# A change to a kernel

A Trainium2 kernel in raw Bass. Each change is traced through the code before it is run; then its result is given, and at the end why.

## The inputs

From the reference program:

~~~python
kernel_name = 'mk_conv_seq_d2_conv_nhwc384_r4_b78b17'
~~~

The reference program's inputs, by name, type and shape:

~~~text
x: float32 [32, 56, 56, 96]
L0_conv_qkv_w: float32 [96, 288]
L0_conv_qkv_b: float32 [288]
L0_conv_proj_w: float32 [96, 96]
L0_conv_proj_b: float32 [96]
L0_conv_tau: float32 [12]
L0_conv_meta_w1: float32 [2, 96]
L0_conv_meta_b1: float32 [96]
L0_conv_meta_w2: float32 [96, 12]
L0_conv_meta_b2: float32 [12]
L0_conv_norm1_g: float32 [96]
L0_conv_norm1_b: float32 [96]
L0_conv_fc1_w: float32 [96, 384]
L0_conv_fc1_b: float32 [384]
L0_conv_fc2_w: float32 [384, 96]
L0_conv_fc2_b: float32 [96]
L0_conv_norm2_g: float32 [96]
L0_conv_norm2_b: float32 [96]
L1_conv_g1: float32 [96]
L1_conv_b1: float32 [96]
L1_conv_w_qkv: float32 [96, 288]
L1_conv_b_qkv: float32 [288]
L1_conv_w_proj: float32 [96, 96]
L1_conv_b_proj: float32 [96]
L1_conv_g2: float32 [96]
L1_conv_b2: float32 [96]
L1_conv_w_fc1: float32 [96, 384]
L1_conv_b_fc1: float32 [384]
L1_conv_w_fc2: float32 [384, 96]
L1_conv_b_fc2: float32 [96]
~~~

## The kernel

This version passes the check below. Parts that the changes do not touch are left out, as marked.

~~~python
from contextlib import ExitStack
import numpy as np
import concourse.bass as bass
from concourse import mybir
F32 = mybir.dt.float32
ALU = mybir.AluOpType
ACT = mybir.ActivationFunctionType
AX = mybir.AxisListType
IMAGES, SIDE, DIM, HIDDEN = 32, 56, 96, 384
PAIRS = 4
WINDOWS = 2 * PAIRS
HALF = 64
CHUNKS = HIDDEN // 128
# ... lines 14 to 19 stand in the diff
    cosine = True
    score_banks = 2
    score_parts = [(0, 0, 4, 0, 0), (1, 0, 2, 0, 196), (1, 2, 2, 1, 0), (2, 0, 4, 1, 98)]
class Plain:
    name, win, heads, shift, eps = "plain", 8, 6, 0, 1e-6
    groups = IMAGES * (SIDE // 8) * (SIDE // 8) // WINDOWS
    cosine = False
    score_banks = 1
    score_parts = [(0, 0, 2, 0, 0), (1, 0, 2, 0, 128), (2, 0, 2, 0, 256)]
STEPS = {
    "setup_zeroed": "buffers cleared", "setup_loaded": "weights in SBUF", "setup_vector": "vector engine's set-up steps",
    "setup_products": "tensor engine's set-up steps", "setup_scalar": "scalar engine's set-up steps",
    "setup_hidden": "a part of the bias network's hidden layer is in PSUM",
    "x_loaded_even": "windows of an even group are in x_in", "x_loaded_odd": "windows of an odd group are in x_in",
    "x2_stored_even": "an even group's result is in DRAM", "x2_stored_odd": "an odd group's result is in DRAM",
    "stats": "partial moments of x_in", "moments": "mean and variance of x_in", "var_eps": "variance + epsilon",
    "rstd": "its power -1/2", "x_norm": "normalised input", "x_res": "input + constant row",
    "x_turned": "input is feature-major in psT", "xT": "... and in SBUF",
    "q_made": "queries in dense bank 0", "k_made": "keys in dense bank 1",
    "q_read": "dense bank 0 read", "k_read": "dense bank 1 read",
    "qk_sq": "squares of queries and keys", "norms_made": "squared norms in the dense banks",
    "sq_norm": "squared norms with their floor in SBUF", "log_norm": "their logarithm", "inv_norm": "1 / norm",
    "q_band": "queries, one copy to a band, other bands zero", "k_hat": "keys ready to be spread over heads",
    "k_heads": "keys spread over heads, for one pair", "v_made": "values in dense bank 0", "v_heads": "... and in SBUF",
# ... lines 44 to 71 left out
def before(group, slot, lag):
    while slot < lag:
        group, slot = group - 1, slot + PAIRS
    return group, slot - lag
def exists(group, groups):
    return not isinstance(group, int) or 0 <= group < groups
# ... lines 78 to 85 left out
def block_program(nc, cfg, src, dst, par, const, psum):
    win, heads, groups = cfg.win, cfg.heads, cfg.groups
    WIN = win * win
    NT = WINDOWS * WIN
    NTP = NT + 16
    D = DIM // heads
    J = 32 // D
    HP = heads // 2
    SC = heads * WIN
    cosine = cfg.cosine
# ... lines 96 to 99 left out
    with ctx:
        def sb(name, shape):
            return ctx.enter_context(nc.sbuf_tensor(f"{cfg.name}_{name}", shape, F32))
        did = {name: ctx.enter_context(nc.semaphore(f"{cfg.name}_{name}")) for name in STEPS}
        if not cosine:
            did.update(q_read=did["q_band"], k_read=did["k_hat"], score_read0=did["shifted"],
                       proj_read=did["x1"], fc2_read=did["x2"])
        def upto(group, index=0, per=1):
            return count_for(group, index, per, groups)
# ... lines 109 to 111 left out
        psM = psum["dense"]
        psO = psum["mixed"]
        ident = sb("ident", [128, 128])
        w_qkv = sb("w_qkv", [128, 3 * DIM])
        b_qk = sb("b_qk", [DIM, 2])
        w_proj = sb("w_proj", [DIM + 1, DIM])
        w_fc1 = sb("w_fc1", [DIM, HIDDEN])
        b_fc1 = sb("b_fc1", [128, CHUNKS])
# ... lines 120 to 138 left out
        x_in = sb("x_in", [128, 2, PAIRS, DIM])
        x_res = sb("x_res", [128, 4, PAIRS, DIM])
        xT = sb("xT", [128, 2, NTP])
        q_band = sb("q_band", [128, 2, BANDS, NTP])
        k_hat = sb("k_hat", [DIM, NT])
        k_heads = sb("k_heads", [128, 2, WINDOWS, J * WIN])
        v_heads = sb("v_heads", [128, 2, PAIRS, HP, 2, 2, D])
# ... lines 146 to 148 left out
        probT = sb("probT", [128, 2, HP * 128])
        total = sb("total", [128, PAIRS, heads])
        inv_total = sb("inv_total", [128, PAIRS, heads])
        mixed = sb("mixed", [128, PAIRS, DIM])
        mixedT = sb("mixedT", [DIM + 1, NTP])
        x1 = sb("x1", [128, PAIRS, DIM])
        x1_res = sb("x1_res", [128, 4, PAIRS, DIM])
        x1T = sb("x1T", [DIM, NT])
        hid = sb("hid", [128, CHUNKS, NTP])
        x2 = sb("x2", [128, 2, PAIRS, DIM])
        if cosine:
            qk = sb("qk", [DIM, 2, NT])
            qk_sq = sb("qk_sq", [DIM, 2, NT])
# ... lines 162 to 167 left out
            y_ln = sb("y_ln", [128, PAIRS, DIM])
# ... lines 169 to 174 left out
        else:
            stats = sb("stats", [128, PAIRS, 6])
            moments = sb("moments", [128, PAIRS, 2])
            var_eps = sb("var_eps", [128, PAIRS])
            rstd = sb("rstd", [128, PAIRS])
            x_norm = sb("x_norm", [128, PAIRS, DIM])
            stats2 = sb("stats2", [128, PAIRS, 6])
            moments2 = sb("moments2", [128, PAIRS, 2])
            var_eps2 = sb("var_eps2", [128, PAIRS])
            rstd2 = sb("rstd2", [128, PAIRS])
            x1_norm = sb("x1_norm", [128, PAIRS, DIM])
# ... lines 186 to 188 left out
        with setup:
            if cosine:
# ... lines 191 to 193 left out
                meta_b1 = setup.enter_context(nc.sbuf_tensor("meta_b1", [DIM, 1], F32))
# ... lines 195 to 232 left out
            with nc.Block() as block:
# ... lines 234 to 239 left out
                def _(pool):
                    nc.gpsimd.memset(w_qkv[:, :], 0.0).then_inc(s_zero, 1)
# ... lines 242 to 338 left out
                if cosine:
                    @block.scalar
                    def _(act):
                        act.wait_ge(s_par, 16 * len(loads))
                        done = 0
                        for order in range(2):
                            cols = WIN * WIN
                            for a in range(0, cols, 480):
# ... lines 347 to 349 left out
                                nc.scalar.activation(hidden[:, order, a:b], psM[0:DIM, 1, 0:b - a], ACT.Relu,
                                                     bias=meta_b1[:, :]).then_inc(s_act, 1)
# ... lines 352 to 358 left out
        def swin_windows(image, wy, tile, move):
            rows = bass.ds(image * SIDE + cfg.shift + win * wy, win) if wy < 7 else None
            for p in range(PAIRS):
                for half in range(2):
                    at = half * HALF
# ... lines 364 to 381 left out
        with nc.Block() as block:
# ... lines 383 to 385 left out
            def _(sp):
                src_rows = src.rearrange("b h w c -> (b h) w c")
                dst_rows = dst.rearrange("b h w c -> (b h) w c")
                def may_load(n):
                    sp.wait_ge(did["x_res"], upto(n - 2))
                    sp.wait_ge(did["x_turned" if cosine else "x_norm"], upto(n - 2))
# ... lines 392 to 410 left out
                else:
# ... lines 412 to 414 left out
                    def load(n, parity):
                        may_load(n)
                        for p in range(PAIRS):
                            rows, cols = place(n, p)
                            sp.dma_start(x_in[:, parity, p, :], src_rows[rows, cols, :]).then_inc(s_load[parity], 16)
# ... lines 420 to 437 left out
            def _(pe):
                def body(g, r):
                    turn, make, out1, out2, mlp, fin = g + 2, g + 1, g - 1, g - 2, g - 3, g - 4
                    qk_of = turn if cosine else make
                    def use_after_norms(bank):
                        if cosine:
                            pe.wait_ge(did["sq_norm"], upto(make))
                        elif bank == 0:
                            pe.wait_ge(did["q_read"], upto(g))
                        else:
                            pe.wait_ge(did["k_read"], upto(g))
                    for slot in range(PAIRS):
                        if exists(g, groups):
                            pe.wait_ge(did["q_band"], upto(g))
                            pe.wait_ge(did["k_heads"], upto(g, slot, PAIRS))
                            ug, us = before(g, slot, 1 if SB == 2 else 2)
                            for bank in range(SB):
                                pe.wait_ge(did[f"score_read{bank}"], upto(ug, us, PAIRS))
                                for band, j0, nj, at_bank, col in cfg.score_parts:
                                    if at_bank != bank:
                                        continue
                                    for half in range(2):
                                        w = 2 * slot + half
                                        last = nc.tensor.matmul(
                                            psS[half * HALF:half * HALF + HALF, bank if SB == 2 else slot % 2,
                                                col:col + nj * WIN],
                                            q_band[:, r % 2, band, w * WIN:w * WIN + HALF],
                                            k_heads[:, r % 2, w, j0 * WIN:(j0 + nj) * WIN], start=True, stop=True)
                                last.then_inc(did[f"scored{bank}"], 1)
# ... lines 467 to 473 stand in the diff
                                last = nc.tensor.matmul(psM[at:at + HALF, 0, p * DIM:(p + 1) * DIM],
                                                        mixedT[0:rows, w * WIN:w * WIN + HALF],
                                                        w_proj[0:rows, :], start=True, stop=True)
                            last.then_inc(did["proj_made"], 1)
                        if slot == 0 and exists(fin, groups):
                            pe.wait_ge(did["hid"], upto(fin, 2, CHUNKS))
                            use_after_norms(1)
                            for p in range(PAIRS):
                                for c in range(CHUNKS):
                                    for half in range(2):
                                        first = (2 * p + half) * WIN
                                        last = nc.tensor.matmul(
                                            psM[half * HALF:(half + 1) * HALF, 1, p * DIM:(p + 1) * DIM],
# ... lines 487 to 492 stand in the diff
                            else:
                                pe.wait_ge(did["x_norm"], upto(turn))
                            pe.wait_ge(did["x1T"], upto(mlp))
                            pe.wait_ge(did["mixedT"], upto(out2))
                            pe.wait_ge(did["xT"], upto(make))
                            for p in range(PAIRS):
# ... lines 499 to 510 stand in the diff
                            pe.wait_ge(did["xT"], upto(turn))
                            for p in range(PAIRS):
                                last = nc.tensor.transpose(psT[0:DIM, p * 128:(p + 1) * 128], mixed[:, p, :], ident[:, :])
                            last.then_inc(did["mixed_turned"], 1)
                        if slot == 2 and exists(qk_of, groups):
# ... lines 516 to 530 stand in the diff
                            pe.wait_ge(did["xT"], upto(turn))
                            for p in range(PAIRS):
                                rows = x1[:, p, :] if cosine else x1_norm[:, p, :]
                                last = nc.tensor.transpose(psT[0:DIM, p * 128:(p + 1) * 128], rows, ident[:, :])
                            last.then_inc(did["x1_turned"], 1)
                        if slot == 3 and cosine and exists(turn, groups):
                            pe.wait_ge(did["qk_sq"], upto(turn))
                            pe.wait_ge(did["q_read"], upto(turn))
                            pe.wait_ge(did["k_read"], upto(turn))
                            for n in range(2):
# ... lines 541 to 561 stand in the diff
                            use_after_norms(0)
                            for w in range(WINDOWS):
                                for odd in range(2):
                                    cols = w_qkv[:, 2 * DIM:3 * DIM].rearrange("c (h o d) -> c h o d", o=2, d=D)[:, :, odd, :]
                                    out = psM[odd * HALF:(odd + 1) * HALF, 0, 0:WINDOWS * HP * D]\
                                        .rearrange("r (p h v d) -> r p h v d", p=PAIRS, h=HP, v=2)[:, w // 2, :, w % 2, :]
                                    last = nc.tensor.matmul(out, xT[:, (r + 1) % 2, w * WIN:w * WIN + HALF], cols,
# ... lines 569 to 580 stand in the diff
                            pe.wait_ge(did["prob"], upto(tg, ts, PAIRS))
                            rg, rs = before(tg, ts, 1 if HP > 3 else 2)
                            pe.wait_ge(did["probT"], upto(rg, rs, PAIRS))
                            for hp in range(HP):
                                bank = hp // 3 if HP > 3 else ts % 2
                                last = nc.tensor.transpose(psP[:, bank, hp % 3 * 128:hp % 3 * 128 + 128],
# ... lines 587 to 597 stand in the diff
                            act.wait_ge(did["prob_turned"], upto(tg, ts, PAIRS))
                            fg, fs = before(tg, ts, 2)
                            act.wait_ge(did["mixed_made"], upto(fg, fs, PAIRS))
                            if HP > 3:
                                frm = psP[:, :, 0:384]
                                to = probT[:, ts % 2, :].rearrange("p (b q) -> p b q", b=2)
                            else:
# ... lines 605 to 610 stand in the diff
                            fg, fs = before(eg, es, 2)
                            act.wait_ge(did["prob_turned"], upto(fg, fs, PAIRS))
                            act.wait_ge(did["total"], upto(fg, fs, PAIRS))
                            nc.scalar.activation(prob[:, es % 2, :, 0:WIN],
                                                 score[:, es % 2, :].rearrange("p (h k) -> p h k", k=WIN),
                                                 ACT.Exp).then_inc(did["prob"], 1)
                        if slot == 0 and cosine:
                            if exists(make, groups):
                                act.wait_ge(did["sq_norm"], upto(make))
                                nc.scalar.activation(sq_norm[:, :, :], sq_norm[:, :, :], ACT.Ln).then_inc(did["log_norm"], 1)
                                act.wait_ge(did["log_norm"], upto(make))
                                nc.scalar.activation(sq_norm[:, :, :], sq_norm[:, :, :], ACT.Exp,
                                                     scale=-0.5).then_inc(did["inv_norm"], 1)
                            if exists(out2, groups):
                                act.wait_ge(did["proj_made"], upto(out2))
                                act.wait_ge(did["y_ln"], upto(mlp))
                                act.wait_ge(did["y_var"], upto(mlp))
                                made = psM[:, 0, 0:PAIRS * DIM]
                                nc.scalar.activation(y[:, :, :].rearrange("p n c -> p (n c)"), made, ACT.Copy)
# ... lines 630 to 635 stand in the diff
                                act.wait_ge(did["k_made"], upto(g))
                                nc.scalar.activation(xT[0:DIM, r % 2, 0:NT].rearrange("p (w t) -> p w t", t=WIN),
                                                     windows_of(psT[0:DIM, :], WIN), ACT.Copy).then_inc(did["xT"], 1)
                            if cosine and exists(fin, groups):
                                act.wait_ge(did["fc2_read"], upto(fin))
# ... lines 641 to 646 stand in the diff
                                for odd in range(2):
                                    rows = slice(odd * HALF, (odd + 1) * HALF)
                                    last = nc.scalar.activation(
# ... lines 650 to 664 stand in the diff
                                act.wait_ge(did["proj_made"], upto(out2))
                                nc.scalar.activation(mixedT[0:DIM, 0:NT].rearrange("p (w t) -> p w t", t=WIN),
                                                     windows_of(psT[0:DIM, :], WIN), ACT.Copy).then_inc(did["mixedT"], 1)
                            if not cosine and exists(make, groups):
                                act.wait_ge(did["k_made"], upto(make))
                                act.wait_ge(did["k_heads"], upto(g, PAIRS - 1, PAIRS))
                                nc.scalar.activation(k_hat[:, :], psM[0:DIM, 1, 0:NT], ACT.Identity,
# ... lines 672 to 678 stand in the diff
                                act.wait_ge(did["x1_turned"], upto(out2))
                                act.wait_ge(did["fc1_made"], upto(mlp, 2, CHUNKS))
                                nc.scalar.activation(x1T[:, :].rearrange("p (w t) -> p w t", t=WIN),
                                                     windows_of(psT[0:DIM, :], WIN), ACT.Copy).then_inc(did["x1T"], 1)
                run_groups(act, groups, body)
            @block.vector
            def _(dve):
                def body(g, r):
                    turn, make, out1, out2, mlp, fin = g + 2, g + 1, g - 1, g - 2, g - 3, g - 4
                    for slot in range(PAIRS):
                        if slot == 1 and not cosine and exists(out2, groups):
                            dve.wait_ge(did["moments2"], upto(mlp))
                            dve.wait_ge(did["x1"], upto(out2))
                            for p in range(PAIRS):
                                last = nc.vector.bn_stats(stats2[:, p, :], x1[:, p, :])
                            last.then_inc(did["stats2"], 1)
                            dve.wait_ge(did["stats2"], upto(out2))
                            dve.wait_ge(did["var_eps2"], upto(mlp))
                        if slot == 3 and not cosine and exists(g + 3, groups):
                            dve.wait_ge(s_load[(r + 1) % 2], moved(g + 3, (r + 1) % 2))
                            for p in range(PAIRS):
                                last = nc.vector.bn_stats(stats[:, p, :], x_in[:, (r + 1) % 2, p, :])
                            last.then_inc(did["stats"], 1)
                            dve.wait_ge(did["stats"], upto(g + 3))
                            dve.wait_ge(did["x_norm"], upto(turn))
                        if exists(g, groups):
# ... lines 705 to 708 left out
                            if cosine:
                                for bank in range(SB):
# ... lines 711 to 713 left out
                                    nc.vector.tensor_tensor(score[:, half, cols], psS[:, bank, 0:SBC],
                                                            kind.rearrange("p o n -> p (o n)"), ALU.add)\
# ... lines 716 to 718 left out
                            else:
# ... lines 720 to 723 left out
                                nc.vector.tensor_tensor(heads_view, from_psum, bcast(top[:, half, :], 2, WIN),
                                                        ALU.subtract).then_inc(did["shifted"], 1)
                        if slot == 1 and not cosine and exists(out2, groups):
                            for p in range(PAIRS):
                                last = nc.vector.bn_aggr(moments2[:, p, :], stats2[:, p, :])
                            last.then_inc(did["moments2"], 1)
                        if slot == 3 and not cosine and exists(g + 3, groups):
                            for p in range(PAIRS):
                                last = nc.vector.bn_aggr(moments[:, p, :], stats[:, p, :])
                            last.then_inc(did["moments"], 1)
                        tg, ts = before(g, slot, 1)
                        if exists(tg, groups):
# ... lines 736 to 741 stand in the diff
                            if cosine:
                                dve.wait_ge(did["z_ln"], upto(g - 5))
                                dve.wait_ge(did["z_sq"], upto(g - 5))
                                nc.vector.tensor_tensor(z[:, :, :], out_of, bcast(row_fc2[:, :], 1, PAIRS),
                                                        ALU.add).then_inc(did["fc2_read"], 1)
                            else:
                                dve.wait_ge(did["x1_res"], upto(fin))
                                dve.wait_ge(s_store[r % 2], moved(fin - 2, r % 2))
                                nc.vector.tensor_tensor(x2[:, r % 2], out_of, x1_res[:, r % 4],
                                                        ALU.add).then_inc(did["x2"], 1)
                        if slot == 0 and not cosine and exists(out2, groups):
                            dve.wait_ge(did["proj_made"], upto(out2))
                            dve.wait_ge(did["x_res"], upto(out2))
                            dve.wait_ge(did["x1_norm"], upto(mlp))
                            dve.wait_ge(did["x1_res"], upto(mlp))
# ... lines 757 to 769 stand in the diff
                                dve.wait_ge(did["scored1"], upto(g - 1, PAIRS - 1, PAIRS))
                                dve.wait_ge(did["k_heads"], upto(g, PAIRS - 1, PAIRS))
                                nc.vector.tensor_tensor(k_hat[:, :], qk[:, 1, :], sq_norm[:, 1, :], ALU.mult)\
                                    .then_inc(did["k_hat"], 1)
                                for band in range(BANDS):
                                    rows = slice(32 * band, 32 * band + 32)
                                    last = nc.vector.tensor_tensor(q_band[rows, (r + 1) % 2, band, 0:NT], qk[rows, 0, :],
                                                                   sq_norm[rows, 0, :], ALU.mult)
                                last.then_inc(did["q_band"], 1)
                            if exists(out2, groups):
                                dve.wait_ge(did["proj_read"], upto(out2))
                                dve.wait_ge(did["y_eps"], upto(mlp))
                                nc.vector.tensor_reduce(y_var[:, :], y_sq[:, :, :], AX.X, ALU.add).then_inc(did["y_var"], 1)
                            if exists(fin, groups):
                                dve.wait_ge(did["z_sq"], upto(fin))
# ... lines 785 to 797 stand in the diff
                                for p in range(PAIRS):
# ... lines 799 to 805 stand in the diff
                                for band in range(BANDS):
                                    rows = slice(32 * band, 32 * band + 32)
# ... lines 808 to 820 stand in the diff
                                dve.wait_ge(did["q_band"], upto(make))
                                nc.vector.tensor_scalar(sq_norm[:, :, :], psM[0:DIM, :, 0:NT], 1e-6, None,
                                                        ALU.max).then_inc(did["sq_norm"], 1)
                            if exists(fin, groups):
                                dve.wait_ge(did["z_rstd"], upto(fin))
                                dve.wait_ge(did["x2"], upto(g - 5))
                                for p in range(PAIRS):
                                    last = nc.vector.scalar_tensor_tensor(z_ln[:, p, :], z[:, p, :], z_rstd[:, p:p + 1],
                                                                          gain2[:, :], ALU.mult, ALU.mult)
                                last.then_inc(did["z_ln"], 1)
                        mg, ms = before(g, slot, 2)
                        if ms % 2 == 1 and exists(mg, groups):
                            dve.wait_ge(did["total"], upto(mg, ms, PAIRS))
                            dve.wait_ge(did["mixed"], upto(mg - 1, ms // 2, 2))
                            nc.vector.reciprocal(inv_total[:, ms - 1:ms + 1, :], total[:, ms - 1:ms + 1, :])\
                                .then_inc(did["inv_total"], 1)
                            dve.wait_ge(did["inv_total"], upto(mg, ms // 2, 2))
                            dve.wait_ge(did["mixed_made"], upto(mg, ms, PAIRS))
                            dve.wait_ge(did["mixed_turned"], upto(mg - 1))
                            for half in range(2):
                                rows = slice(half * HALF, (half + 1) * HALF)
                                made = psO[rows, 0:4 * DIM].rearrange("r (n v o d) -> r n v o d", v=2, o=2, d=D)[:, :, half]
                                inv = inv_total[rows, ms - 1:ms + 1, :].rearrange("r p (h o) -> r (p h) o", o=2)
                                out = mixed[rows, ms - 1:ms + 1, :].rearrange("r p (h o d) -> r (p h) o d", o=2, d=D)
                                last = nc.vector.tensor_tensor(out, made, bcast(inv, 3, D), ALU.mult)
                            last.then_inc(did["mixed"], 1)
                run_groups(dve, groups, body)
            @block.gpsimd
            def _(pool):
                def body(g, r):
                    turn, make, out1, out2, mlp, fin = g + 2, g + 1, g - 1, g - 2, g - 3, g - 4
                    for slot in range(PAIRS):
# ... lines 853 to 858 left out
                        if slot == 0 and exists(make, groups):
                            pool.wait_ge(s_load[(r + 1) % 2], moved(make, (r + 1) % 2))
                            pool.wait_ge(did["x1"], upto(mlp))
                            nc.gpsimd.tensor_tensor(x_res[:, (r + 1) % 4], x_in[:, (r + 1) % 2],
                                                    bcast(res_row1[:, :], 1, PAIRS), ALU.add).then_inc(did["x_res"], 1)
                        if slot == 0 and cosine and exists(g - 5, groups):
                            pool.wait_ge(did["z_ln"], upto(g - 5))
                            pool.wait_ge(did["x1_res"], upto(g - 5))
# ... lines 867 to 869 left out
                        if slot == 1 and exists(out2, groups):
                            if cosine:
                                pool.wait_ge(did["y_var"], upto(out2))
                                pool.wait_ge(did["y_rstd"], upto(mlp))
                                nc.gpsimd.tensor_tensor(y_eps[:, :], y_var[:, :], epsilon[:, :], ALU.add)\
                                    .then_inc(did["y_eps"], 1)
                                pool.wait_ge(did["y_eps"], upto(out2))
                                pool.wait_ge(did["y_ln"], upto(mlp))
                                nc.gpsimd.tensor_tensor(y_rstd[:, :], y_eps[:, :], half_power[:, :], ALU.pow)\
                                    .then_inc(did["y_rstd"], 1)
                            else:
                                pool.wait_ge(did["moments2"], upto(out2))
                                pool.wait_ge(did["rstd2"], upto(mlp))
                                nc.gpsimd.tensor_tensor(var_eps2[:, :], moments2[:, :, 1], epsilon[:, :], ALU.add)\
                                    .then_inc(did["var_eps2"], 1)
                                pool.wait_ge(did["var_eps2"], upto(out2))
                                pool.wait_ge(did["x1_norm"], upto(mlp))
                                nc.gpsimd.tensor_tensor(rstd2[:, :], var_eps2[:, :], half_power[:, :], ALU.pow)\
                                    .then_inc(did["rstd2"], 1)
                                pool.wait_ge(did["x2"], upto(g - 6))
                                pool.wait_ge(did["x1"], upto(out2))
                                nc.gpsimd.tensor_tensor(x1_res[:, (r + 2) % 4], x1[:, :, :],
                                                        bcast(row_fc2[:, :], 1, PAIRS), ALU.add).then_inc(did["x1_res"], 1)
                        if slot == 2 and cosine:
                            if exists(fin, groups):
                                pool.wait_ge(did["z_var"], upto(fin))
                                pool.wait_ge(did["z_rstd"], upto(g - 5))
                                nc.gpsimd.tensor_tensor(z_eps[:, :], z_var[:, :], epsilon[:, :], ALU.add)\
                                    .then_inc(did["z_eps"], 1)
                                pool.wait_ge(did["z_eps"], upto(fin))
# ... lines 900 to 905 stand in the diff
                                pool.wait_ge(did[f"scored{SB - 1}"], upto(g - 1, PAIRS - 1, PAIRS))
                            for p in ((0, 1, 2, 3) if not cosine else (0, 1) if slot == 2 else (2, 3)):
                                for half in range(2):
                                    w = 2 * p + half
                                    last = nc.gpsimd.tensor_tensor(
                                        k_heads[0:DIM, (r + 1) % 2, w, :].rearrange("c (j k) -> c j k", j=J),
# ... lines 912 to 924 stand in the diff
                                                    bcast(res_row2[:, :], 1, PAIRS), ALU.add).then_inc(did["x1_res"], 1)
                        if slot == 3 and not cosine and exists(g + 3, groups):
                            pool.wait_ge(did["moments"], upto(g + 3))
                            pool.wait_ge(did["rstd"], upto(turn))
                            nc.gpsimd.tensor_tensor(var_eps[:, :], moments[:, :, 1], epsilon[:, :], ALU.add)\
                                .then_inc(did["var_eps"], 1)
                            pool.wait_ge(did["var_eps"], upto(g + 3))
                            pool.wait_ge(did["x_norm"], upto(turn))
                            nc.gpsimd.tensor_tensor(rstd[:, :], var_eps[:, :], half_power[:, :], ALU.pow)\
                                .then_inc(did["rstd"], 1)
                run_groups(pool, groups, body)
def two_blocks(nc, x, out, params, const):
    scratch = nc.dram_tensor("between_blocks", [IMAGES, SIDE, SIDE, DIM], F32, kind="Internal").ap()
    with ExitStack() as ctx:
        def pb(name, shape):
            return ctx.enter_context(nc.psum_tensor(name, shape, F32))
        psum = {"scores": pb("ps_scores", [128, 2, BANK]), "probs": pb("ps_probs", [128, 2, BANK]),
                "turn": pb("ps_turn", [128, BANK]), "dense": pb("ps_dense", [128, 2, BANK]),
                "mixed": pb("ps_mixed", [128, BANK])}
        block_program(nc, Swin, x, scratch, params["L0"], const, psum)
        block_program(nc, Plain, scratch, out, params["L1"], const, psum)
def shape_constants():
# ... lines 947 to 962 left out
    for order in range(2):
        at = np.array([token(order, n) for n in range(49)])
# ... lines 965 to 998 left out
~~~

## The check

Each version is built for the chip and then run in the instruction-level simulator with its race detector on. The run must end, and the outputs must be finite and agree with the reference within bounds. A version can fail by a data race, a semaphore race, a deadlock, NaN or inf, wrong values, a read of memory that it has not written, or a refusal by the build. The simulator fills memory that was never written with NaN and refuses most reads of bytes that still belong to an earlier tile.

## Change 1, to the kernel above

~~~diff
--- before.py
+++ after.py
@@ -14,6 +14,7 @@
 BANDS = 3
 BANK = 512
 EXP_SET = "natural_log_exp_and_others"
+GELU_SET = "gelu_and_others"
 class Swin:
     name, win, heads, shift, eps = "swin", 7, 12, 3, 1e-5
     groups = IMAGES * (SIDE // 7) * (SIDE // 7) // WINDOWS
@@ -467,7 +468,7 @@
                         if slot == 0 and exists(out2, groups):
                             pe.wait_ge(did["mixedT"], upto(out2))
                             use_after_norms(0)
-                            pe.wait_ge(did["hid"], upto(fin, 1, CHUNKS))
+                            pe.wait_ge(did["hid"], upto(fin, 2, CHUNKS))
                             rows = DIM + 1 if cosine else DIM
                             for w in range(WINDOWS):
                                 at, p = w % 2 * HALF, w // 2
@@ -487,6 +488,12 @@
                                             hid[:, c, first:first + HALF],
                                             w_fc2[:, c, :], start=(c == 0), stop=(c == CHUNKS - 1))
                             last.then_inc(did["fc2_made"], 1)
+                        if slot == 1 and exists(mlp, groups):
+                            pe.wait_ge(did["x1T"], upto(mlp))
+                            pe.wait_ge(did["fc2_read"], upto(fin))
+                            use_after_norms(1)
+                            nc.tensor.matmul(psM[:, 1, 0:NT], w_fc1[:, 0:128], x1T[:, :],
+                                             start=True, stop=True).then_inc(did["fc1_made"], 1)
                         if slot == 1 and exists(turn, groups):
                             if cosine:
                                 pe.wait_ge(s_load[r % 2], moved(turn, r % 2))
@@ -499,12 +506,6 @@
                                 rows = x_in[:, r % 2, p, :] if cosine else x_norm[:, p, :]
                                 last = nc.tensor.transpose(psT[0:DIM, p * 128:(p + 1) * 128], rows, ident[:, :])
                             last.then_inc(did["x_turned"], 1)
-                        if slot == 1 and exists(mlp, groups):
-                            pe.wait_ge(did["x1T"], upto(mlp))
-                            pe.wait_ge(did["fc2_read"], upto(fin))
-                            use_after_norms(1)
-                            nc.tensor.matmul(psM[:, 1, 0:NT], w_fc1[:, 0:128], x1T[:, :],
-                                             start=True, stop=True).then_inc(did["fc1_made"], 1)
                         if slot == 2 and exists(out1, groups):
                             pe.wait_ge(did["mixed"], upto(out1, 1, 2))
                             pe.wait_ge(did["x1T"], upto(mlp))
@@ -516,15 +517,30 @@
                             at = (r + (0 if cosine else 1)) % 2
                             pe.wait_ge(did["xT"], upto(qk_of))
                             pe.wait_ge(did["hid"], upto(mlp, 1, CHUNKS))
+                            pe.wait_ge(did["fc2_read"], upto(fin))
+                            use_after_norms(1)
+                            nc.tensor.matmul(psM[0:DIM, 1, 0:NT], w_qkv[0:DIM, DIM:2 * DIM], xT[0:DIM, at, 0:NT],
+                                             start=True, stop=True).then_inc(did["k_made"], 1)
+                            pe.wait_ge(did["hid"], upto(mlp, 2, CHUNKS))
                             pe.wait_ge(did["v_heads"], upto(make))
                             pe.wait_ge(did["proj_read"], upto(out2))
                             nc.tensor.matmul(psM[0:DIM, 0, 0:NT], w_qkv[0:DIM, 0:DIM], xT[0:DIM, at, 0:NT],
                                              start=True, stop=True).then_inc(did["q_made"], 1)
-                            pe.wait_ge(did["hid"], upto(mlp, 2, CHUNKS))
-                            pe.wait_ge(did["fc2_read"], upto(fin))
-                            use_after_norms(1)
-                            nc.tensor.matmul(psM[0:DIM, 1, 0:NT], w_qkv[0:DIM, DIM:2 * DIM], xT[0:DIM, at, 0:NT],
-                                             start=True, stop=True).then_inc(did["k_made"], 1)
+                        ag, as_ = before(g, slot, 2)
+                        if exists(ag, groups):
+                            pe.wait_ge(did["v_heads"], upto(ag))
+                            pe.wait_ge(did["probT"], upto(ag, as_, PAIRS))
+                            if as_ % 2 == 0:
+                                mg, ms = before(ag, as_, 2)
+                                pe.wait_ge(did["mixed"], upto(mg, ms // 2, 2))
+                            at = (r + (0 if slot >= 2 else 1)) % 2
+                            for hp in range(HP):
+                                last = nc.tensor.matmul(
+                                    psO[:, (as_ % 2) * 2 * DIM:(as_ % 2 + 1) * 2 * DIM]
+                                    .rearrange("r (h n) -> r h n", h=HP)[:, hp, :],
+                                    probT[:, as_ % 2, hp * 128:(hp + 1) * 128],
+                                    v_heads[:, at, as_, hp].rearrange("r v o d -> r (v o d)"), start=True, stop=True)
+                            last.then_inc(did["mixed_made"], 1)
                         if slot == 3 and exists(out2, groups):
                             pe.wait_ge(did["x1" if cosine else "x1_norm"], upto(out2))
                             pe.wait_ge(did["mixedT"], upto(out1))
@@ -541,21 +557,6 @@
                                 last = nc.tensor.matmul(psM[0:DIM, n, 0:NT], same_head[:, :], qk_sq[:, n, :],
                                                         start=True, stop=True)
                             last.then_inc(did["norms_made"], 1)
-                        ag, as_ = before(g, slot, 2)
-                        if exists(ag, groups):
-                            pe.wait_ge(did["v_heads"], upto(ag))
-                            pe.wait_ge(did["probT"], upto(ag, as_, PAIRS))
-                            if as_ % 2 == 0:
-                                mg, ms = before(ag, as_, 2)
-                                pe.wait_ge(did["mixed"], upto(mg, ms // 2, 2))
-                            at = (r + (0 if slot >= 2 else 1)) % 2
-                            for hp in range(HP):
-                                last = nc.tensor.matmul(
-                                    psO[:, (as_ % 2) * 2 * DIM:(as_ % 2 + 1) * 2 * DIM]
-                                    .rearrange("r (h n) -> r h n", h=HP)[:, hp, :],
-                                    probT[:, as_ % 2, hp * 128:(hp + 1) * 128],
-                                    v_heads[:, at, as_, hp].rearrange("r v o d -> r (v o d)"), start=True, stop=True)
-                            last.then_inc(did["mixed_made"], 1)
                         if slot == 1 and exists(make, groups):
                             pe.wait_ge(did["xT"], upto(make))
                             pe.wait_ge(did["proj_read"], upto(out2))
@@ -569,12 +570,8 @@
                                                             start=True, stop=True)
                             last.then_inc(did["v_made"], 1)
                         if slot == 1 and exists(mlp, groups):
-                            pe.wait_ge(did["v_heads"], upto(make))
-                            pe.wait_ge(did["proj_read"], upto(out2))
-                            nc.tensor.matmul(psM[:, 0, 0:NT], w_fc1[:, 128:256], x1T[:, :],
-                                             start=True, stop=True).then_inc(did["fc1_made"], 1)
                             pe.wait_ge(did["hid"], upto(mlp, 0, CHUNKS))
-                            nc.tensor.matmul(psM[:, 1, 0:NT], w_fc1[:, 256:384], x1T[:, :],
+                            nc.tensor.matmul(psM[:, 1, 0:NT], w_fc1[:, 128:256], x1T[:, :],
                                              start=True, stop=True).then_inc(did["fc1_made"], 1)
                         tg, ts = before(g, slot, 1)
                         if exists(tg, groups):
@@ -587,11 +584,22 @@
                                                            prob[:, ts % 2, 2 * hp:2 * hp + 2, :].rearrange("p h k -> p (h k)"),
                                                            ident[:, :])
                             last.then_inc(did["prob_turned"], 1)
+                        if slot == 1 and exists(mlp, groups):
+                            pe.wait_ge(did["v_heads"], upto(make))
+                            pe.wait_ge(did["proj_read"], upto(out2))
+                            nc.tensor.matmul(psM[:, 0, 0:NT], w_fc1[:, 256:384], x1T[:, :],
+                                             start=True, stop=True).then_inc(did["fc1_made"], 1)
                 run_groups(pe, groups, body)
             @block.scalar
             def _(act):
                 def body(g, r):
                     turn, make, out1, out2, mlp, fin = g + 2, g + 1, g - 1, g - 2, g - 3, g - 4
+                    def gelu(c):
+                        if exists(mlp, groups):
+                            act.wait_ge(did["fc1_made"], upto(mlp, c, CHUNKS))
+                            act.wait_ge(did["fc2_made"], upto(fin))
+                            nc.scalar.activation(hid[:, c, 0:NT], psM[:, 1 if c < 2 else 0, 0:NT], ACT.Gelu,
+                                                 bias=b_fc1[:, c:c + 1]).then_inc(did["hid"], 1)
                     for slot in range(PAIRS):
                         tg, ts = before(g, slot, 2)
                         if exists(tg, groups):
@@ -605,6 +613,9 @@
                                 frm = psP[:, ts % 2, 0:384]
                                 to = probT[:, ts % 2, :]
                             nc.scalar.activation(to, frm, ACT.Copy).then_inc(did["probT"], 1)
+                        if slot == 2:
+                            gelu(2)
+                            act.preload_act_table_set(EXP_SET)
                         eg, es = before(g, slot, 1)
                         if exists(eg, groups):
                             act.wait_ge(did["shifted"], upto(eg, es, PAIRS))
@@ -630,6 +641,7 @@
                                 nc.scalar.activation(y_sq[:, :, :].rearrange("p n c -> p (n c)"), made, ACT.Square,
                                                      scale=DIM ** -0.5).then_inc(did["proj_read"], 1)
                         if slot == 1:
+                            act.preload_act_table_set(GELU_SET)
                             if exists(turn, groups):
                                 act.wait_ge(did["x_turned"], upto(turn))
                                 act.wait_ge(did["v_made"], upto(g))
@@ -641,6 +653,7 @@
                                 act.wait_ge(did["z_var"], upto(g - 5))
                                 nc.scalar.activation(z_sq[:, :, :], z[:, :, :], ACT.Square,
                                                      scale=DIM ** -0.5).then_inc(did["z_sq"], 1)
+                            gelu(0)
                             if exists(make, groups):
                                 act.wait_ge(did["v_made"], upto(make))
                                 act.wait_ge(did["mixed_made"], upto(g - 1, PAIRS - 1, PAIRS))
@@ -650,15 +663,7 @@
                                         v_heads[rows, (r + 1) % 2].rearrange("r p h v o d -> r (p h v) o d")[:, :, odd, :],
                                         psM[rows, 0, 0:WINDOWS * HP * D].rearrange("r (n d) -> r n d", d=D), ACT.Copy)
                                 last.then_inc(did["v_heads"], 1)
-                            if exists(mlp, groups):
-                                for c in range(CHUNKS):
-                                    act.wait_ge(did["fc1_made"], upto(mlp, c, CHUNKS))
-                                    if c == 0:
-                                        act.wait_ge(did["fc2_made"], upto(fin))
-                                    nc.scalar.activation(hid[:, c, 0:NT], psM[:, (c + 1) % 2, 0:NT], ACT.Gelu,
-                                                         bias=b_fc1[:, c:c + 1]).then_inc(did["hid"], 1)
-                                if cosine:
-                                    act.preload_act_table_set(EXP_SET)
+                            gelu(1)
                         if slot == 2:
                             if exists(out1, groups):
                                 act.wait_ge(did["mixed_turned"], upto(out1))
@@ -672,7 +677,7 @@
                                                      bias=b_qk[:, 1:2]).then_inc(did["k_hat"], 1)
                         if slot == 3:
                             if cosine and exists(turn, groups):
-                                act.wait_ge(did["k_read"], upto(turn))
+                                act.wait_ge(did["q_read"], upto(turn))
                                 act.wait_ge(did["norms_made"], upto(make))
                                 nc.scalar.activation(qk_sq[:, :, :], qk[:, :, :], ACT.Square).then_inc(did["qk_sq"], 1)
                             if exists(out2, groups):
@@ -736,6 +741,13 @@
                             dve.wait_ge(did["prob"], upto(tg, ts, PAIRS))
                             nc.vector.tensor_reduce(total[:, ts, :], prob[:, ts % 2, :, 0:WIN], AX.X, ALU.add)\
                                 .then_inc(did["total"], 1)
+                        if slot == 0 and not cosine and exists(turn, groups):
+                            dve.wait_ge(did["rstd"], upto(turn))
+                            dve.wait_ge(did["x_turned"], upto(make))
+                            for p in range(PAIRS):
+                                last = nc.vector.tensor_scalar(x_norm[:, p, :], x_in[:, r % 2, p, :], moments[:, p, 0:1],
+                                                               rstd[:, p:p + 1], ALU.subtract, ALU.mult)
+                            last.then_inc(did["x_norm"], 1)
                         if slot == 0 and exists(fin, groups):
                             dve.wait_ge(did["fc2_made"], upto(fin))
                             out_of = psM[:, 1, 0:PAIRS * DIM].rearrange("p (n c) -> p n c", c=DIM)
@@ -757,13 +769,6 @@
                             nc.vector.tensor_tensor(x1[:, :, :], psM[:, 0, 0:PAIRS * DIM]
                                                     .rearrange("p (n c) -> p n c", c=DIM), x_res[:, (r + 2) % 4],
                                                     ALU.add).then_inc(did["x1"], 1)
-                        if slot == 0 and not cosine and exists(turn, groups):
-                            dve.wait_ge(did["rstd"], upto(turn))
-                            dve.wait_ge(did["x_turned"], upto(make))
-                            for p in range(PAIRS):
-                                last = nc.vector.tensor_scalar(x_norm[:, p, :], x_in[:, r % 2, p, :], moments[:, p, 0:1],
-                                                               rstd[:, p:p + 1], ALU.subtract, ALU.mult)
-                            last.then_inc(did["x_norm"], 1)
                         if slot == 1 and cosine:
                             if exists(make, groups):
                                 dve.wait_ge(did["inv_norm"], upto(make))
@@ -785,13 +790,6 @@
                                 dve.wait_ge(did["z_eps"], upto(g - 5))
                                 nc.vector.tensor_reduce(z_var[:, :], z_sq[:, :, :], AX.X, ALU.add).then_inc(did["z_var"], 1)
                         if slot == 2 and cosine:
-                            if exists(turn, groups):
-                                dve.wait_ge(did["q_band"], upto(make))
-                                dve.wait_ge(did["qk_sq"], upto(make))
-                                for n, name in enumerate(("q", "k")):
-                                    dve.wait_ge(did[f"{name}_made"], upto(turn))
-                                    nc.vector.tensor_scalar(qk[:, n, :], psM[0:DIM, n, 0:NT], b_qk[:, n:n + 1],
-                                                            None, ALU.add).then_inc(did[f"{name}_read"], 1)
                             if exists(out2, groups):
                                 dve.wait_ge(did["y_rstd"], upto(out2))
                                 dve.wait_ge(did["x1"], upto(mlp))
@@ -799,7 +797,21 @@
                                     last = nc.vector.scalar_tensor_tensor(y_ln[:, p, :], y[:, p, :], y_rstd[:, p:p + 1],
                                                                           gain1[:, :], ALU.mult, ALU.mult)
                                 last.then_inc(did["y_ln"], 1)
+                            if exists(turn, groups):
+                                dve.wait_ge(did["q_band"], upto(make))
+                                dve.wait_ge(did["qk_sq"], upto(make))
+                                for n, name in ((1, "k"), (0, "q")):
+                                    dve.wait_ge(did[f"{name}_made"], upto(turn))
+                                    nc.vector.tensor_scalar(qk[:, n, :], psM[0:DIM, n, 0:NT], b_qk[:, n:n + 1],
+                                                            None, ALU.add).then_inc(did[f"{name}_read"], 1)
                         if slot == 2 and not cosine:
+                            if exists(out2, groups):
+                                dve.wait_ge(did["rstd2"], upto(out2))
+                                dve.wait_ge(did["x1_turned"], upto(mlp))
+                                for p in range(PAIRS):
+                                    last = nc.vector.tensor_scalar(x1_norm[:, p, :], x1[:, p, :], moments2[:, p, 0:1],
+                                                                   rstd2[:, p:p + 1], ALU.subtract, ALU.mult)
+                                last.then_inc(did["x1_norm"], 1)
                             if exists(make, groups):
                                 dve.wait_ge(did["q_made"], upto(make))
                                 dve.wait_ge(did["scored0"], upto(g - 1, PAIRS - 1, PAIRS))
@@ -808,13 +820,6 @@
                                     last = nc.vector.tensor_scalar(q_band[rows, (r + 1) % 2, band, 0:NT],
                                                                    psM[rows, 0, 0:NT], b_qk[rows, 0:1], None, ALU.add)
                                 last.then_inc(did["q_band"], 1)
-                            if exists(out2, groups):
-                                dve.wait_ge(did["rstd2"], upto(out2))
-                                dve.wait_ge(did["x1_turned"], upto(mlp))
-                                for p in range(PAIRS):
-                                    last = nc.vector.tensor_scalar(x1_norm[:, p, :], x1[:, p, :], moments2[:, p, 0:1],
-                                                                   rstd2[:, p:p + 1], ALU.subtract, ALU.mult)
-                                last.then_inc(did["x1_norm"], 1)
                         if slot == 3 and cosine:
                             if exists(turn, groups):
                                 dve.wait_ge(did["norms_made"], upto(turn))
@@ -900,6 +905,13 @@
                                 pool.wait_ge(did["z_ln"], upto(g - 5))
                                 nc.gpsimd.tensor_tensor(z_rstd[:, :], z_eps[:, :], half_power[:, :], ALU.pow)\
                                     .then_inc(did["z_rstd"], 1)
+                        if slot == 2 and cosine and exists(out2, groups):
+                            pool.wait_ge(did["y_ln"], upto(out2))
+                            pool.wait_ge(did["x1_turned"], upto(mlp))
+                            pool.wait_ge(did["x1_res"], upto(mlp))
+                            pool.wait_ge(did["x_res"], upto(out2))
+                            nc.gpsimd.tensor_tensor(x1[:, :, :], y_ln[:, :, :], x_res[:, (r + 2) % 4], ALU.add)\
+                                .then_inc(did["x1"], 1)
                         if exists(make, groups) and slot in ((2, 3) if cosine else (3,)):
                             if slot == (2 if cosine else 3):
                                 pool.wait_ge(did["k_hat"], upto(make))
@@ -912,13 +924,7 @@
                                         bcast(k_hat[:, w * WIN:(w + 1) * WIN], 1, J),
                                         bcast(head_mask[:, :], 2, WIN), ALU.mult)
                                 last.then_inc(did["k_heads"], 1)
-                        if slot == 2 and cosine and exists(out2, groups):
-                            pool.wait_ge(did["y_ln"], upto(out2))
-                            pool.wait_ge(did["x1_turned"], upto(mlp))
-                            pool.wait_ge(did["x1_res"], upto(mlp))
-                            pool.wait_ge(did["x_res"], upto(out2))
-                            nc.gpsimd.tensor_tensor(x1[:, :, :], y_ln[:, :, :], x_res[:, (r + 2) % 4], ALU.add)\
-                                .then_inc(did["x1"], 1)
+                        if slot == 3 and cosine and exists(out2, groups):
                             pool.wait_ge(did["x2"], upto(g - 6))
                             pool.wait_ge(did["x1"], upto(out2))
                             nc.gpsimd.tensor_tensor(x1_res[:, (r + 2) % 4], x1[:, :, :],
~~~

### Trace

1. Hunks in order.
- New constant `GELU_SET`.
- PE slot 0: the projection waits `hid` at (fin, 2) instead of (fin, 1).
- PE slot 1: fc1 chunk 0 (bank 1) moves ahead of the `x_turned` transposes.
- PE slot 2: k (bank 1) now comes before q (bank 0), with waits regrouped.
- PE: the attention matmuls (psO) move ahead of the slot 3 blocks.
- PE slot 1: chunk 1 goes to bank 1, and chunk 2 to bank 0 after the prob transposes.
- ACT: `gelu(c)` helper. Order is gelu 0, `v_heads`, gelu 1 in slot 1, then gelu 2 in slot 2. The EXP preload moves to slot 2, no longer only for cosine, and a GELU preload is added in slot 1.
- ACT slot 3: `qk_sq` waits `q_read`, not `k_read`.
- DVE: plain `x_norm` moves ahead of the fc2 and x1 work. Cosine `y_ln` precedes the qk reads, now k then q. Plain `x1_norm` precedes `q_band`.
- Pool, cosine: `x1` precedes `k_heads` in slot 2, and `x1_res` moves to slot 3.

2. Chunk mapping. PE writes `psM[:, 1]` from `w_fc1[:, 0:128]`, `psM[:, 1]` from `128:256`, `psM[:, 0]` from `256:384`. `gelu` reads `1 if c < 2 else 0` and writes `hid[:, c]` with `b_fc1[:, c:c + 1]`. All three pairs agree, and `fc1_made` rises in the order c = 0, 1, 2. NT is 8*49 = 392 (swin) or 8*64 = 512 (plain), which fits one 2 KiB bank.

3. Bank 1 through a middle group g. fc2(fin) is written in slot 0 after `use_after_norms(1)`. Chunk 0 waits `fc2_read` at fin. Chunk 1 waits `hid` at (mlp, 0), so gelu 0 has read. k waits `hid` at (mlp, 1), so gelu 1 has read. The next fc2 waits `sq_norm` (cosine) or `k_hat` (plain). Every write follows the previous reader.

4. Bank 0. Does the projection overwrite chunk 2 of the previous group before gelu 2 reads it? At g that chunk belongs to fin, and the new wait `upto(fin, 2, CHUNKS)` covers it. v waits `proj_read`. Chunk 2 waits `v_heads` at make and `proj_read`. q waits `hid` at (mlp, 2), `v_heads` and `proj_read`.

5. Tail of the run: g = groups + 2, so mlp exists and out2 does not. No projection waits on chunk 2 of fin there. fc2 at slot 0 waits `hid` at (fin, 2) on the same PE queue, before chunk 2 of mlp. At the head, g = 2 or less, mlp is negative, so fc1 is skipped and the waits name absent groups. `upto` goes through `count_for`, whose body is left out; the old waits used it on the same absent groups.

6. Reversing k and q: who used `k_made` to mean that q was done as well? ACT writes `xT[0:DIM, r % 2]` for turn after `x_turned` at turn, `v_made` at g and `k_made` at g. The old contents belong to group g, whose q matmul now follows its k. In plain, q(g) is issued in slot 2 of g-1; in cosine, in slot 2 of g-2. `x_turned` at turn is issued in slot 1 of g, after either. The Trainium skill's TensorE page states that MATMULs start and complete in program order, so `x_turned` implies q(g). No overwrite race.

7. `qk_sq` reads both halves of `qk` and, for the writes of those halves, waits only `q_read`. DVE writes half 1 (`k_read`), then half 0 (`q_read`). The skill's VectorE page says a held next operation starts after the pipe empties, but also that the drain is no visibility fence within the engine. Here the reader is ACT, waiting for completion of the later of two writes. The TensorE page describes ACT and DVE queues as strict FIFO, so the later increment should stand for both. This is one-semaphore cover, like `last.then_inc` after several DVE writes. PE's norms still wait `q_read` and `k_read`.

8. PE/ACT cycle in slot 1? ACT: probT(g-1,3), exp(g,0), xT, z_sq, gelu 0, `v_heads`, gelu 1. PE: scores(g,1), chunk 0, `x_turned`, attention(g-1,3), v, chunk 1, prob transposes (g,0), chunk 2. xT needs `x_turned`, with nothing after it. gelu 0 needs chunk 0. `v_heads` needs v and mixed_made(g-1,3), both issued before chunk 1. Chunk 1 needs gelu 0. Chunk 2 needs `v_heads`. The prob transposes need exp(g,0), at ACT's slot 1 top. No cycle.

9. Slot 2: ACT first does probT(g,0), needing prob_turned(g,0), which PE issues before chunk 2. Then gelu 2 needs chunk 2, issued at the end of slot 1. PE's k needs gelu 1 and q needs gelu 2; attention(g,0) needs probT(g,0), already past. exp(g,1) after gelu 2 waits `shifted` from slot 1 of Pool (cosine) or DVE (plain), which does not need slot 2 work. `mixedT` waits `mixed_turned`, issued before k.

10. Slot 3: attention(g,1) now precedes `x1_turned` and the norms. It waits probT(g,1), at ACT's slot 3 top, which needs prob_turned(g,1) from the end of PE slot 2. ACT reaches it without any PE slot 3 work. Its psO half is the odd one; the even one waited `mixed`, so DVE's read of the earlier pair is over. Its own `v_heads` and `probT` waits moved with it.

11. `hid` overwrite: each `gelu` waits `fc2_made` at fin, the last reader of `hid`. `x1T` is rewritten after `fc1_made` at (mlp, 2), still the last issued chunk.

12. Tables. Slot 1 exp(g,0) precedes the GELU preload; exp(g,1) in slot 2 follows the EXP preload; Ln in slot 0 is in the natural-log-exp set. Copy is filler in every set. Square (z_sq) sits between the GELU preload and gelu 0; the skill's list does not name Square there, but says a pass places a load before any activation that needs one. That costs time, not values. `gelu_and_others` is a listed set name.

13. DVE moves. `x_norm` at g waits rstd(g+2), from pool slot 3 of g-1, and x_turned(g+1), from PE slot 1 of g-1; neither needs DVE slot 0 of g. `x1_norm` waits rstd2(g-2) from pool slot 1, fed by DVE slot 1. `y_ln` waits y_rstd(g-2), pool slot 1 again. The qk writes keep `q_band` and `qk_sq` at make. Does moving q_band later starve anyone? Its users are PE scores of g+1 and PE waits in the next group.

14. Pool. `x1` waits y_ln(g-2), which DVE issues before its qk reads, plus x1_turned(g-3) and x1_res(g-3), the latter issued in slot 3 of g-1. `x1_res` in slot 3 waits x2(g-6) and x1(g-2), and writes slot (r+2)%4, whose previous reader was x2(g-6). The next x1 write waits x1_res, and x2 at g-5 waits x1_res(g-5), made two groups earlier. Of `x1` and `x1_res`, PE's slot 3 `x1_turned` waits only `x1`. The slot 0 `x_res` write waits x1(g-3), the reader of slot (r+1)%4.

15. Weighing. No missing wait or cycle was found. The riskiest access is ACT's rewrite of `xT` while `k_made` no longer covers q; `act.wait_ge(did["x_turned"], upto(turn))` closes it. What remains is the hidden counting code and how the build treats the preloads. The forecast is a pass.

Verdict before the run: it passes the check (chance of passing: 87 in 100).

### Result

The version passed the check.

## Why change 1 passed

A near version read memory that it had not written, or went out of bounds:

~~~text
RuntimeError: Attempt to read data for sbuf tensor swin_qk (id: 47) accessed memory that's partially uninitialized
~~~

From that version to this one:

~~~diff
--- before.py
+++ after.py
@@ -678,5 +678,5 @@
                         if slot == 3:
                             if cosine and exists(turn, groups):
-                                act.wait_ge(did["k_read"], upto(turn))
+                                act.wait_ge(did["q_read"], upto(turn))
                                 act.wait_ge(did["norms_made"], upto(make))
                                 nc.scalar.activation(qk_sq[:, :, :], qk[:, :, :], ACT.Square).then_inc(did["qk_sq"], 1)
~~~

The weakest place is `qk_sq` on the scalar engine. `nc.scalar.activation(qk_sq[:, :, :], qk[:, :, :], ACT.Square)` reads both halves of `qk` behind one wait. The vector loop used to run over `("q", "k")`, so `k_read` came last and covered both. It is now `for n, name in ((1, "k"), (0, "q"))`: half 1 is written first and half 0 last. The wait moved with it, to `act.wait_ge(did["q_read"], upto(turn))`.

The near version differs only in that line and still waits on `k_read`. Its other wait, `norms_made` at `make`, belongs to the group before. On the first trip the scalar engine could therefore start once half 1 was written, while half 0 had never been written. The message says a read of `swin_qk` met memory that is "partially uninitialized", which fits exactly; that half 0 is the missing part is read from the code, as the message names no half. In later groups the same gap would let Square take old queries (not run).

The rule comes from the code: one wait for several writes must name the increment of the last write, or one that can only come once that write is done. That it also covers the earlier one rests on the vector engine finishing in order. The skill pages give strict FIFO for that queue; the pass settles nothing about the chip.

The trace in hindsight. The forecast was right. Step 7 decided it: it saw that `qk_sq` reads both halves and that `q_read` is now the later increment. Step 15 nevertheless ranked the rewrite of `xT` as riskiest, though the near version broke at `qk`.

Step 14 is false in "made two groups earlier": `x1_res` is made for `out2 = g - 2`, so `x1_res(g-5)` comes from slot 3 of group g-3, three groups before g. The conclusion stands.

Step 5 rested on the left-out body of `count_for`, and step 12 left the place of Square in the table sets open. The pass settles the counts and the acceptance of the preloads in the simulator; what the preloads cost on a chip is not run.

To carry over. When a change swaps two writes that each raise their own semaphore, check every reader that takes both results behind a single wait, and see that this wait names the write that now comes last, or something that can only come once that write is done.
